# A change to a kernel

A Trainium2 kernel in raw Bass. Each change is traced through the code before it is run; then its result is given, and at the end why.

## The inputs

From the reference program:

~~~python
kernel_name = 'mk_decoder_postln_d1_seqx_r8_b4dd00'
~~~

The reference program's inputs, by name, type and shape:

~~~text
x: float32 [4, 256, 256]
ctx_1024: float32 [4, 256, 128]
L0_attn_wq: float32 [2048, 256]
L0_attn_wk: float32 [2048, 256]
L0_attn_wv: float32 [2048, 256]
L0_attn_wo: float32 [256, 2048]
L0_attn_q_norm_w: float32 [128]
L0_attn_k_norm_w: float32 [128]
L0_attn_rope_cos: float32 [256, 64]
L0_attn_rope_sin: float32 [256, 64]
L0_xattn_in_proj_w: float32 [256, 128]
L0_xattn_conv_w: float32 [256, 4]
L0_xattn_conv_b: float32 [256]
L0_xattn_x_proj_w: float32 [40, 256]
L0_xattn_dt_proj_w: float32 [256, 8]
L0_xattn_dt_proj_b: float32 [256]
L0_xattn_A_log: float32 [256, 16]
L0_xattn_D: float32 [256]
L0_ffn_gate_kernel: float32 [256, 8]
L0_ffn_wi_0: float32 [8, 256, 256]
L0_ffn_wi_1: float32 [8, 256, 256]
L0_ffn_wo: float32 [8, 256, 256]
~~~

## The kernel

This version passes the check below. Parts that the changes do not touch are left out, as marked.

~~~python
from contextlib import ExitStack
import numpy as np
import concourse.bass as bass
from concourse import mybir
ALU = mybir.AluOpType
ACT = mybir.ActivationFunctionType
F32 = mybir.dt.float32
F32R = mybir.dt.float32r
I32 = mybir.dt.int32
ds = bass.ds
P = 128
B, T, D = 4, 256, 256
N = B * T
NT = T // P
KD = D // P
HEADS, DH = 16, 128
G = 4
GROUPS = HEADS // G
GW = G * DH
DM, DI, DS, DC, DR = 128, 256, 16, 4, 8
NC = DI // P
E, M = 8, 256
KM = M // P
CAP = 50.0
RMS_EPS, LN_EPS = 1e-6, 1e-5
CAP_SCALE = DH ** -0.5 / CAP
MAGIC = float(0x5F3759DF)
HI, LO = 0, 1
K, Q, V = 0, 1, 2
FILLS = [(K, 0), (Q, 0), (K, 1), (Q, 1), (V, 0), (V, 1)]
NF = len(FILLS)
K_TURN, O_TURN, Q_TURN, Y_TURN, TURNS, EVACS, FIRST = 0, 2, 4, 6, 7, 6, 4
NEWTON = 3
CHAIN = 3 + 3 * NEWTON
def build(nc, xT, x, wkqv, woT, qw, kw, cosT, sinT, ctxT, in_projT, channels, x_projT,
          dt_projT, gate, experts, out):
    with ExitStack() as ctx:
        def sb(name, shape, dt=F32):
            return ctx.enter_context(nc.sbuf_tensor(name, shape, dt))
        def sem(name):
            return ctx.enter_context(nc.semaphore(name))
        bank = [ctx.enter_context(nc.psum_tensor(f"bank{i}", [P, 512], F32)) for i in range(8)]
        proj, turn, score = bank[0:2], bank[2:4], bank[4:6]
        pv_bank, bc_bank = bank[6], bank[7]
        ident = sb("ident", [P, P])
# ... lines 46 to 51 left out
        xhl = sb("xhl", [P, 2, KD, N], F32R)
# ... lines 53 to 66 left out
        rz = sb("rz", [P, 2, NT])
        o_s = sb("o_s", [P, NT, GW])
        oT = sb("oT", [P, G, T])
        y_acc = sb("y_acc", [P, B, NT, D])
        xn = sb("xn", [P, B, NT, D])
# ... lines 72 to 80 left out
        delta = sb("delta", [P, NC, N])
        du = sb("du", [P, NC, N])
        y_m = sb("y_m", [P, NC, N])
# ... lines 84 to 88 left out
        gate_s = sb("gate_s", [P, KD, E])
        bn = sb("bn", [P, B * NT, 6])
        mv = sb("mv", [P, B * NT, 2])
        ln_r = sb("ln_r", [P, B * NT])
        lx = sb("lx", [P, B * NT])
        lt = sb("lt", [P, B * NT])
        gl = sb("gl", [P, B * NT, E])
        rank = sb("rank", [P, E])
        g1 = sb("g1", [P, B * NT, E])
        g2 = sb("g2", [P, B * NT, E])
        oh1 = sb("oh1", [P, B * NT, E])
        cwt = sb("cwt", [P, B * NT, E])
        m1 = sb("m1", [P, B * NT])
        m2 = sb("m2", [P, B * NT])
        mr = sb("mr", [P, B * NT])
        w1 = sb("w1", [P, B * NT])
        w2 = sb("w2", [P, B * NT])
# ... lines 106 to 109 left out
        one_p = xn[:, :, :, :].rearrange("p b t d -> p (b t d)").rearrange("p (c n) -> p c n", c=NC)
        wq_raw = wraw[:, :].rearrange("p (x k n) -> p x k n", x=3, k=KD)
        wq_hl = whl[:, :, :].rearrange("p h (x k n) -> p h x k n", x=3, k=KD)
# ... lines 113 to 120 stand in the diff
        s_zeroed, s_inw, s_chan, s_small, s_x, s_tab, s_wo = (sem(n) for n in (
            "zeroed", "in_proj_loaded", "channels_loaded", "small_loaded", "x_loaded", "tables_loaded", "wo_loaded"))
        s_ctx = [sem(f"ctx_loaded{half}") for half in range(2)]
        s_wraw = [sem(f"raw_loaded{x}") for x in range(3)]
        s_xn = sem("xn_loaded")
        s_eraw = [sem(f"expert_loaded{p}") for p in range(2)]
# ... lines 127 to 134 left out
        s_whi, s_split = sem("w_high"), [sem(f"w_split{x}") for x in range(3)]
        s_proj, s_copied, s_squared, s_stat, s_scaled = (sem(n) for n in (
            "projected", "proj_copied", "squared", "norm_step", "q_scaled"))
        s_turned, s_evac, s_yadd, s_scores, s_tanh, s_exp, s_masked = (sem(n) for n in (
            "turned", "turn_copied", "y_added", "scored", "tanh_done", "exp_done", "masked"))
        s_pv, s_rz, s_onorm = sem("pv_done"), sem("z_inverted"), sem("o_normed")
# ... lines 141 to 152 stand in the diff
        @block.sync
        def _(sp):
            sp.dma_start(in_w[:, :], in_projT).then_inc(s_inw, 16)
            for half in range(2):
                at = slice(half * 512, (half + 1) * 512)
                sp.dma_start(ctx_s[:, at], ctxT[:, at]).then_inc(s_ctx[half], 16)
# ... lines 159 to 170 left out
            with sp.Fori(0, GROUPS - 1) as i:
                for x_ in range(3):
                    sp.wait_ge(s_split[x_], i + 1)
                    src = wkqv[ds(i + 1, 1), x_].rearrange("o (k p) n -> p (o k) n", p=P)
# ... lines 175 to 179 left out
            for e in range(2):
                sp.dma_start(wf_raw[:, e].rearrange("p m k n -> p (m k) n"),
                             experts[e].rearrange("(a p) n -> p a n", p=P)).then_inc(s_eraw[e], 16)
            with sp.Fori(0, E // 2 - 1) as i:
                for p in range(2):
# ... lines 185 to 195 stand in the diff
                for n, (s, m) in enumerate(pairs):
                    pe.matmul(dst, s[HI], m[HI], start=n == 0, stop=False)
                    pe.matmul(dst, s[HI], m[LO], start=False, stop=False)
                    last = pe.matmul(dst, s[LO], m[HI], start=False, stop=n == len(pairs) - 1)
                return last
# ... lines 201 to 285 left out
            def project_out(i, n):
                for t in range(NT):
                    for h in range(G):
                        w = wo_s[:, ds(i * G + h, 1), :].rearrange("p o n -> p (o n)")
# ... lines 290 to 296 stand in the diff
                evacs = U * EVACS + FIRST
                def ahead(f):
                    if f >= 2 and after:
                        fill(U + 1, (u + 1) % B, f, first if f == 4 else None)
                    if f < 2 and after2:
                        if f == 0 and u == 0:
# ... lines 303 to 309 stand in the diff
                values(U, u, 0)
# ... lines 311 to 316 left out
                if after:
                    pe.wait_ge(s_evac, evacs)
                    turn_k(U + 1, 0, n0 + K_TURN)
                    pe.wait_ge(s_yadd, U + 1)
                    turn_k(U + 1, 1, n0 + K_TURN + 1)
                ahead(5)
# ... lines 323 to 328 stand in the diff
                    pe.wait_ge(s_evac, evacs + (K_TURN + 2))
                    turn_o(U, 1, n0 + O_TURN + 1)
                else:
                    turn_o(U, 0, n0)
                    pe.wait_ge(s_yadd, U + 1)
                    turn_o(U, 1, n0 + 1)
                ahead(1)
                if after:
                    for t in range(NT):
# ... lines 338 to 347 stand in the diff
            pe.wait_ge(s_const, 1)
# ... lines 349 to 357 left out
            with pe.Fori(0, GROUPS - 1) as i:
# ... lines 359 to 410 stand in the diff
                    if not (last_pair and q == 3):
                        nq = (q + 1) % 4
# ... lines 413 to 419 stand in the diff
        def _(act):
            def copy_proj(U, par, f):
                part, t = FILLS[f]
                act.wait_ge(s_proj, U * NF + (f + 1))
# ... lines 424 to 508 left out
            def softcap(U, u, h):
                act.wait_ge(s_scores, U * 4 + (h + 1))
                act.activation(pT[:, h, 0:T], score[h % 2][:, 0:T], ACT.Tanh, scale=rs[:, u % 2, 0, h:h + 1])
                act.activation(pT[:, h, T:T + P], score[h % 2][:, T:T + P], ACT.Tanh,
                               scale=rs[:, u % 2, 2, h:h + 1]).then_inc(s_tanh, 1)
# ... lines 514 to 516 left out
            def decay(U, u, j):
                if u == 2 and j == 0:
                    act.wait_ge(s_delta, 2)
                act.wait_ge(s_scan, U * 4 + (j + 1))
                for c in range(NC):
# ... lines 522 to 528 stand in the diff
                    if f >= 2 and after:
                        copy_proj(U + 1, (u + 1) % 2, f)
                    if f < 2 and after2:
                        copy_proj(U + 2, u % 2, f)
                softcap(U, u, 0)
                exps(U, 0)
                softcap(U, u, 1)
                exps(U, 1)
                ahead(2)
                softcap(U, u, 2)
                exps(U, 2)
                ahead(3)
                decay(U, u, 1)
                softcap(U, u, 3)
                exps(U, 3)
                ahead(4)
                if after:
                    if u == B - 1:
                        act.wait_ge(s_fcur, i + 2)
                    copy_k(0, n0 + K_TURN, count + K_TURN)
                    copy_k(1, n0 + K_TURN + 1, count + (K_TURN + 1))
# ... lines 550 to 555 stand in the diff
                    copy_turned(oT, t, n0 + k, count + k)
                if after:
                    for t in range(NT):
                        copy_turned(qT, t, n0 + Q_TURN + t, count + (Q_TURN + t))
                ahead(1)
                if after:
# ... lines 562 to 567 stand in the diff
            copy_proj(1, 1, 0)
# ... lines 569 to 574 left out
            with act.Fori(0, GROUPS - 1) as i:
# ... lines 576 to 591 stand in the diff
            def high(S, par, m):
                act.wait_ge(s_h, S * 2 + (m + 1))
                act.activation(h_hl[par][:, HI, m, :], h32[:, par, m, :], ACT.Copy).then_inc(s_hhi, 1)
            def step(S, par):
                silu(S, 0)
# ... lines 597 to 609 stand in the diff
                for tap in range(1, DC):
                    for c in range(NC):
                        n = 2 * half + c
                        src = bank[2 + n][:, :].rearrange("p (b t) -> p b t", b=2)[:, :, 0:T - tap]
                        acc = y_m[:, c, half * 512:(half + 1) * 512].rearrange("p (b t) -> p b t", b=2)[:, :, tap:T]
# ... lines 615 to 644 left out
            def chain_steps(x, y, t, first, final, s, at):
                steps = [first]
                steps.append(lambda: dve.tensor_scalar(t.bitcast(I32), x.bitcast(I32), 1, None, ALU.logical_shift_right))
                steps.append(lambda: dve.tensor_scalar(y.bitcast(I32), t.bitcast(I32), -1.0, MAGIC, ALU.mult, ALU.add))
                for k in range(NEWTON):
                    dst = final if k == NEWTON - 1 else y
                    steps.append(lambda: dve.tensor_tensor(t, y, y, ALU.mult))
                    steps.append(lambda: dve.scalar_tensor_tensor(out=t, in0=t, scalar=-0.5, in1=x, op0=ALU.mult, op1=ALU.mult))
                    steps.append(lambda dst=dst: dve.scalar_tensor_tensor(out=dst, in0=t, scalar=1.5, in1=y, op0=ALU.add, op1=ALU.mult))
                for n, make in enumerate(steps):
                    if n:
                        dve.wait_ge(s, at + n)
                    make().then_inc(s, 1)
                    yield
            def norm_factors(U, par):
                c2 = CAP_SCALE ** 2
                def first():
                    dve.wait_ge(s_squared, U * 4 + 4)
                    dve.tensor_scalar(nx[:, 1::2, :], ss[:, 1::2, :], 1.0 / DH, RMS_EPS, ALU.mult, ALU.add)
                    return dve.tensor_scalar(nx[:, 0::2, :], ss[:, 0::2, :], 1.0 / (DH * c2), RMS_EPS / c2, ALU.mult, ALU.add)
                return chain_steps(nx[:, :, :], ny[:, :, :], nt[:, :, :], first, rs[:, par], s_stat, U * CHAIN)
            def run(steps, n=CHAIN):
                for _ in range(n):
                    next(steps, None)
# ... lines 669 to 727 left out
            def invert_z(U, h):
                dve.wait_ge(s_pv, U * 4 + (h + 1))
                z = pv_bank[:, :].rearrange("p (t c) -> p t c", t=NT)[:, :, DH:DH + 1]
                dve.reciprocal(rz[:, h % 2, :].rearrange("p (t o) -> p t o", o=1), z).then_inc(s_rz, 1)
            def norm_o(U, h):
                dve.wait_ge(s_rz, U * 4 + (h + 1))
# ... lines 734 to 740 stand in the diff
                    if f >= 2 and after:
                        squares_of(U + 1, f)
                    if f < 2 and after2:
                        squares_of(U + 2, f)
                def weights(part, at):
                    if splits and u == B - 2:
                        dve.wait_ge(s_copied, (U + 1) * NF + at)
                        if part == Q:
# ... lines 749 to 780 stand in the diff
                scan_in(U, u, 2)
                run(nf)
# ... lines 783 to 787 left out
                if splits and u == B - 1:
                    group_columns(i + 1)
# ... lines 790 to 795 stand in the diff
                                  turn[n_y % 2][:, :], ALU.add).then_inc(s_yadd, 1)
            dve.wait_ge(s_fac, 3)
            dve.tensor_scalar(f_cur[:, :], f_s[:, 0:G], 1.0, None, ALU.mult).then_inc(s_fcur, 1)
# ... lines 799 to 827 left out
            dve.wait_ge(s_du[0], 1)
# ... lines 829 to 939 stand in the diff
                dve.tensor_tensor(h32[:, par, m, :], sg[:, m, :], bank[2 * m + 1][:, :], ALU.mult).then_inc(s_h, 1)
            def low(S, par, m):
# ... lines 942 to 983 stand in the diff
            pool.memset(ident[:, :], 0.0)
# ... lines 985 to 1026 left out
            at = slice(512, N)
            pool.wait_ge(s_drop, 2)
            pool.tensor_tensor(du[:, :, at], du[:, :, at], one_p[:, :, at], ALU.subtract).then_inc(s_log1p[1], 1)
# ... lines 1030 to 1042 stand in the diff
                if more:
# ... lines 1044 to 1049 stand in the diff
            with pool.Fori(0, GROUPS - 1) as i:
# ... lines 1051 to 1057 stand in the diff
    a = {k.replace("L0_", ""): np.asarray(v) for k, v in inputs.items()}
# ... lines 1059 to 1093 left out
~~~

## The check

Each version is built for the chip and then run in the instruction-level simulator with its race detector on. The run must end, and the outputs must be finite and agree with the reference within bounds. A version can fail by a data race, a semaphore race, a deadlock, NaN or inf, wrong values, a read of memory that it has not written, or a refusal by the build. The simulator fills memory that was never written with NaN and refuses most reads of bytes that still belong to an earlier tile. The race detector takes semaphore waits and drains, with what follows from them, as order. Queue order serves between TensorE's matmuls and transposes, except in the row-tile case below; on another engine it does not order a compute instruction's write after an earlier compute instruction's read, whatever the distance. It also counts as data races, when nothing orders them, two engines on one PSUM bank and 32-partition quadrant, reads included; two matmuls from different row tiles of one tiling mode into one bank and quadrant; and two Pool instructions in which different Q7 cores both read or both write the same 16 partitions, the cores being counted from each operand's start partition. A wait on an engine's compute instruction covers its earlier compute instructions. Most reads of SBUF or PSUM bytes last written under another tensor's name are refused, padding included.

## Change 1, to the kernel above

~~~diff
--- before.py
+++ after.py
@@ -113,8 +113,8 @@
         wf_raw = wraw[:, :].rearrange("p (s m k n) -> p s m k n", s=2, m=3, k=KD)
         wf_hl = whl[:, :, :].rearrange("p h (s m k n) -> p h s m k n", s=2, m=3, k=KD)
         x2T = u_s
-        tanh_s = delta[:, :, :].rearrange("p c n -> p (c n)").rearrange("p (b t d) -> p b t d", b=B, t=NT)
-        gated = du[:, :, :].rearrange("p c n -> p (c n)").rearrange("p (b c l) -> p b c l", b=B, c=NC)
+        gate_in = delta
+        gated = du
         sg = dA[:, :, :, :].rearrange("p s c t -> p s (c t)")
         h_hl = [xd_hl[:, :, :].rearrange("p h (m n) -> p h m n", m=KM), h_odd[:, :, :, :]]
         h32 = qk[:, :, :].rearrange("p (r m) n -> p r m n", r=2)
@@ -141,12 +141,15 @@
         s_fcur, s_ystart = sem("score_factors"), sem("y_started")
         s_cur, s_bc, s_bcfree, s_dA, s_dbu, s_scan, s_ysum = (sem(n) for n in (
             "group_columns", "bc_spread", "bc_used", "dA_ready", "dbu_ready", "scanned", "y_summed"))
-        s_mid, s_tg, s_gt, s_x2, s_x2T, s_x2c, s_logit, s_ge = (sem(n) for n in (
-            "mid_step", "tanh_gate", "gated_turned", "x2_ready", "x2_turned", "x2_copied", "logits", "gate_exp"))
+        s_radd, s_mid, s_gate, s_gt, s_tg, s_x2, s_x2T, s_x2c, s_logit = (sem(n) for n in (
+            "x_added", "x1_ready", "gate_ready", "gated", "gated_turned", "x2_ready", "x2_turned", "x2_copied", "logits"))
+        s_a, s_b, s_c = ([sem(f"{n}{b}") for b in range(B)] for n in ("norm1_step", "norm2_step", "norm3_step"))
+        s_gd, s_ge, s_rank = sem("logit_gap"), sem("gap_exp"), sem("rank_made")
+        s_route = [sem(f"router_step{half}") for half in range(2)]
         s_x2hi, s_x2hl, s_ehi, s_esplit = sem("x2_high"), sem("x2_split"), sem("expert_high"), sem("expert_split")
         s_h0, s_h1, s_sg, s_h, s_hhi, s_hlo, s_out, s_outfree = (sem(n) for n in (
             "h0_done", "h1_done", "silu_done", "h_ready", "h_high", "h_low", "out_done", "out_added"))
-        s_store, s_fin, s_own = sem("stored"), sem("normed"), sem("dve_step")
+        s_store, s_fin = sem("stored"), sem("normed")
         block = ctx.enter_context(nc.Block())
         def bcast(ap, shape):
             return ap.broadcast_to(shape)
@@ -185,11 +188,10 @@
                     sp.wait_ge(s_esplit, i * 2 + (p + 1))
                     src = experts[ds(i * 2 + (2 + p), 1)].rearrange("o (a p) n -> p (o a) n", p=P)
                     sp.dma_start(wf_raw[:, p].rearrange("p m k n -> p (m k) n"), src).then_inc(s_eraw[p], 16)
-            for half in range(2):
-                sp.wait_ge(s_fin, half + 1)
-                sp.dma_start(out.rearrange("(b t p) d -> p b t d", p=P, t=NT)[:, 2 * half:2 * half + 2],
-                             xn[:, 2 * half:2 * half + 2]).then_inc(s_store, 16)
-            sp.wait_ge(s_store, 32)
+            for b in range(B):
+                sp.wait_ge(s_fin, b + 1)
+                sp.dma_start(out.rearrange("(b t p) d -> p b t d", p=P, t=NT)[:, b], xn[:, b]).then_inc(s_store, 16)
+            sp.wait_ge(s_store, 16 * B)
         @block.tensor
         def _(pe):
             def three_pass(dst, pairs):
@@ -290,7 +292,51 @@
                         last = pe.matmul(turn[n % 2][:, t * D:(t + 1) * D], oT[:, h, t * P:(t + 1) * P], w,
                                          start=h == 0, stop=h == G - 1)
                 last.then_inc(s_turned, 1)
-            def unit(i, u, after, after2):
+            gate_bank, x2_bank = [score[0], score[0], score[0], pv_bank], [score[1], proj[1], bc_bank, bc_bank]
+            logit_bank = [score[1], pv_bank]
+            def turn_gated(b):
+                pe.wait_ge(s_gt, b + 1)
+                for l in range(NT):
+                    for c in range(NC):
+                        last = pe.transpose(gate_bank[b][:, l * DI + c * P:l * DI + (c + 1) * P],
+                                            gated[:, c, b * T + l * P:b * T + (l + 1) * P], ident[:, :])
+                last.then_inc(s_tg, 1)
+            def turn_x2(b):
+                pe.wait_ge(s_x2, b + 1)
+                for k in range(KD):
+                    for t in range(NT):
+                        last = pe.transpose(x2_bank[b][:, k * T + t * P:k * T + (t + 1) * P],
+                                            xn[:, b, t, k * P:(k + 1) * P], ident[:, :])
+                last.then_inc(s_x2T, 1)
+            def logits(half):
+                pe.wait_ge(s_x2c, 2 * half + 2)
+                for n in range(4 * half, 4 * half + 4):
+                    for k in range(KD):
+                        last = pe.matmul(logit_bank[half][:, n * E:(n + 1) * E], x2T[:, k, n * P:(n + 1) * P],
+                                         gate_s[:, k, :], start=k == 0, stop=k == KD - 1)
+                last.then_inc(s_logit, 1)
+            def hidden(S, e, slot, half, ms=range(KM)):
+                if half == 0:
+                    pe.wait_ge(s_esplit, e + 1)
+                for m in ms:
+                    if not (isinstance(S, int) and S == 0):
+                        pe.wait_ge(s_h, S * 2 + (m - 1))
+                    for w, s_done in ((0, s_h0), (1, s_h1)):
+                        pairs = [((wf_hl[:, HI, slot, w, k, m * P:(m + 1) * P], wf_hl[:, LO, slot, w, k, m * P:(m + 1) * P]),
+                                  (xhl[:, HI, k, half * 512:(half + 1) * 512], xhl[:, LO, k, half * 512:(half + 1) * 512]))
+                                 for k in range(KD)]
+                        three_pass(bank[2 * m + w][:, :], pairs).then_inc(s_done, 1)
+            def down(S, slot, par):
+                pe.wait_ge(s_hlo, S * 2 + 2)
+                for r in range(2):
+                    pe.wait_ge(s_outfree, S * 2 + (r + 1))
+                    for t in range(2):
+                        at = (2 * r + t) * P
+                        pairs = [((h_hl[par][:, HI, m, at:at + P], h_hl[par][:, LO, m, at:at + P]),
+                                  (wf_hl[:, HI, slot, 2, m, :], wf_hl[:, LO, slot, 2, m, :])) for m in range(KM)]
+                        last = three_pass(bank[4 + r][:, t * D:(t + 1) * D], pairs)
+                    last.then_inc(s_out, 1)
+            def unit(i, u, after, after2, ending=False):
                 U = i * B + u
                 first, second = (i + 1 if u == B - 1 else None), (i + 1 if u == B - 2 else None)
                 n0 = TURNS * u
@@ -303,7 +349,11 @@
                             pe.wait_ge(s_xsplit, 2 * KD)
                         fill(U + 2, (u + 2) % B, f, second)
                 spread(U, i, u, 0)
+                if ending and u >= 2:
+                    pe.wait_ge(s_b[u - 2], 1)
                 scores(U, 0)
+                if ending and u == 3:
+                    pe.wait_ge(s_x2hi, 1)
                 scores(U, 1)
                 ahead(2)
                 scores(U, 2)
@@ -323,6 +373,9 @@
                 values(U, u, 3)
                 spread(U, i, u, 2)
                 ahead(0)
+                if ending and u == 3:
+                    pe.wait_ge(s_copied, U * NF + NF)
+                    turn_x2(1)
                 if after:
                     pe.wait_ge(s_evac, evacs + (K_TURN + 1))
                     turn_o(U, 0, n0 + O_TURN)
@@ -338,10 +391,16 @@
                         pe.wait_ge(s_evac, evacs + (O_TURN + t + 1))
                         turn_q(U + 1, t, n0 + Q_TURN + t)
                 spread(U, i, u, 3)
+                if ending and u >= 1:
+                    pe.wait_ge(s_tanh, U * 4 + 4)
+                    if u == 2:
+                        turn_x2(0)
+                    turn_gated(u - 1)
                 if after:
                     pe.wait_ge(s_evac, evacs + (Q_TURN + 1))
                     project_out(i, n0 + Y_TURN)
                 else:
+                    logits(0)
                     pe.wait_ge(s_evac, evacs + 2)
                     project_out(i, n0 + 2)
             pe.wait_ge(s_z, 1)
@@ -359,52 +418,26 @@
                 for u in range(B):
                     unit(i, u, True, True)
             for u in range(B):
-                unit(GROUPS - 1, u, u < B - 1, u < B - 2)
-            for b in range(B):
-                pe.wait_ge(s_gt, b + 1)
-                for l in range(NT):
-                    for c in range(NC):
-                        last = pe.transpose(bank[b % 4][:, l * DI + c * P:l * DI + (c + 1) * P],
-                                            gated[:, b, c, l * P:(l + 1) * P], ident[:, :])
-                last.then_inc(s_tg, 1)
-            for b in range(B):
-                pe.wait_ge(s_x2, b + 1)
-                for k in range(KD):
-                    for t in range(NT):
-                        last = pe.transpose(bank[b % 4][:, k * T + t * P:k * T + (t + 1) * P],
-                                            xn[:, b, t, k * P:(k + 1) * P], ident[:, :])
-                last.then_inc(s_x2T, 1)
-            for b in range(B):
-                pe.wait_ge(s_x2c, b + 1)
-                for t in range(NT):
-                    at = b * T + t * P
-                    for k in range(KD):
-                        last = pe.matmul(bank[7][:, (b * NT + t) * E:(b * NT + t + 1) * E], x2T[:, k, at:at + P],
-                                         gate_s[:, k, :], start=k == 0, stop=k == KD - 1)
-            last.then_inc(s_logit, 1)
-            def hidden(S, e, slot, half):
-                if half == 0:
-                    pe.wait_ge(s_esplit, e + 1)
-                for m in range(KM):
-                    if not (isinstance(S, int) and S == 0):
-                        pe.wait_ge(s_h, S * 2 + (m - 1))
-                    for w, s_done in ((0, s_h0), (1, s_h1)):
-                        pairs = [((wf_hl[:, HI, slot, w, k, m * P:(m + 1) * P], wf_hl[:, LO, slot, w, k, m * P:(m + 1) * P]),
-                                  (xhl[:, HI, k, half * 512:(half + 1) * 512], xhl[:, LO, k, half * 512:(half + 1) * 512]))
-                                 for k in range(KD)]
-                        three_pass(bank[2 * m + w][:, :], pairs).then_inc(s_done, 1)
-            def down(S, slot, par):
-                pe.wait_ge(s_hlo, S * 2 + 2)
-                for r in range(2):
-                    pe.wait_ge(s_outfree, S * 2 + (r + 1))
-                    for t in range(2):
-                        at = (2 * r + t) * P
-                        pairs = [((h_hl[par][:, HI, m, at:at + P], h_hl[par][:, LO, m, at:at + P]),
-                                  (wf_hl[:, HI, slot, 2, m, :], wf_hl[:, LO, slot, 2, m, :])) for m in range(KM)]
-                        last = three_pass(bank[4 + r][:, t * D:(t + 1) * D], pairs)
-                    last.then_inc(s_out, 1)
+                unit(GROUPS - 1, u, u < B - 1, u < B - 2, True)
+            pe.wait_ge(s_x2hl, 2)
+            hidden(0, 0, 0, 0, [0])
+            pe.wait_ge(s_yadd, GROUPS * B + 1)
+            hidden(0, 0, 0, 0, [1])
+            pe.wait_ge(s_bcfree, GROUPS * B * 4 + 1)
+            hidden(1, 1, 1, 0)
+            turn_x2(2)
+            turn_gated(3)
+            down(0, 0, 0)
+            down(1, 1, 1)
+            pe.wait_ge(s_x2hi, 3)
+            turn_x2(3)
+            logits(1)
             pe.wait_ge(s_x2hl, B)
-            hidden(0, 0, 0, 0)
+            hidden(2, 0, 0, 1)
+            down(2, 0, 0)
+            hidden(3, 1, 1, 1)
+            hidden(4, 2, 0, 0)
+            down(3, 1, 1)
             def experts_pair(i, last_pair):
                 for q in range(4):
                     S = i * 4 + q
@@ -413,7 +446,7 @@
                         e = i * 2 + ((q + 1) // 2)
                         hidden(S + 1, e, nq // 2, nq % 2)
                     down(S, q // 2, q % 2)
-            with pe.Fori(0, E // 2 - 1) as i:
+            with pe.Fori(1, E // 2 - 1) as i:
                 experts_pair(i, False)
             experts_pair(E // 2 - 1, True)
         @block.scalar
@@ -522,7 +555,21 @@
                     last = act.activation(dA[:, j % 2, c, :], delta[:, c, u * T:(u + 1) * T], ACT.Exp,
                                           scale=a_cur[:, c, j:j + 1])
                 last.then_inc(s_dA, 1)
-            def unit(i, u, after, after2):
+            x2_bank = [score[1], proj[1], bc_bank, bc_bank]
+            def gate(b):
+                act.wait_ge(s_mid, b + 1)
+                act.activation(gate_in[:, :, b * T:(b + 1) * T], y_acc[:, b], ACT.Silu).then_inc(s_gate, 1)
+            def copy_x2(b):
+                at = slice(b * T, (b + 1) * T)
+                src = x2_bank[b][:, :].rearrange("p (k t) -> p k t", k=KD)
+                act.wait_ge(s_x2T, b + 1)
+                act.activation(x2T[:, :, at], src, ACT.Copy).then_inc(s_x2c, 1)
+                act.activation(xhl[:, HI, :, at], src, ACT.Copy).then_inc(s_x2hi, 1)
+            def gap_exp(half):
+                n = slice(4 * half, 4 * half + 4)
+                act.wait_ge(s_gd, half + 1)
+                act.activation(w1[:, n], m2[:, n], ACT.Exp).then_inc(s_ge, 1)
+            def unit(i, u, after, after2, ending=False):
                 U = i * B + u
                 n0, count = TURNS * u, U * TURNS + FIRST
                 def ahead(f):
@@ -550,6 +597,10 @@
                 decay(U, u, 2)
                 ahead(5)
                 decay(U, u, 3)
+                if ending and u >= 1:
+                    gate(u - 1)
+                if ending and u == 3:
+                    copy_x2(1)
                 ahead(0)
                 for t in range(NT):
                     k = (O_TURN if after else 0) + t
@@ -562,6 +613,8 @@
                     if u == B - 1:
                         act.wait_ge(s_cur, i + 2)
                     decay(U + 1, (u + 1) % B, 0)
+                if ending and u == 2:
+                    copy_x2(0)
             act.wait_ge(s_fcur, 1)
             for t in range(NT):
                 copy_k(t, t, t)
@@ -576,16 +629,7 @@
                 for u in range(B):
                     unit(i, u, True, True)
             for u in range(B):
-                unit(GROUPS - 1, u, u < B - 1, u < B - 2)
-            for b in range(B):
-                act.wait_ge(s_mid, b + 1)
-                act.activation(tanh_s[:, b], y_acc[:, b], ACT.Tanh, scale=0.5).then_inc(s_tanh, 1)
-            for b in range(B):
-                act.wait_ge(s_x2T, b + 1)
-                act.activation(x2T[:, :, b * T:(b + 1) * T], bank[b % 4][:, :].rearrange("p (k t) -> p k t", k=KD),
-                               ACT.Copy).then_inc(s_x2c, 1)
-            act.wait_ge(s_ge, 1)
-            act.activation(w1[:, :], m2[:, :], ACT.Exp).then_inc(s_ge, 1)
+                unit(GROUPS - 1, u, u < B - 1, u < B - 2, True)
             def silu(S, m):
                 act.wait_ge(s_h0, S * 2 + (m + 1))
                 act.activation(sg[:, m, :], bank[2 * m][:, :], ACT.Silu).then_inc(s_sg, 1)
@@ -597,13 +641,32 @@
                 silu(S, 1)
                 high(S, par, 0)
                 high(S, par, 1)
-            with act.Fori(0, E // 2) as i:
+            gap_exp(0)
+            act.wait_ge(s_scan, GROUPS * B * 4 + 2)
+            silu(0, 0)
+            silu(0, 1)
+            high(0, 0, 0)
+            high(0, 0, 1)
+            gate(3)
+            silu(1, 0)
+            silu(1, 1)
+            copy_x2(2)
+            high(1, 1, 0)
+            high(1, 1, 1)
+            copy_x2(3)
+            gap_exp(1)
+            step(2, 0)
+            step(3, 1)
+            with act.Fori(1, E // 2) as i:
                 for q in range(4):
                     step(i * 4 + q, q % 2)
         @block.vector
         def _(dve):
             dve.memset(xp_w[:, :, :], 0.0)
             dve.memset(dt_w[:, :], 0.0).then_inc(s_zeroed, 1)
+            for e in range(E):
+                last = dve.memset(rank[:, e:e + 1], float(E - e))
+            last.then_inc(s_rank, 1)
             dve.memset(rz[:, :, :], 0.0).then_inc(s_scan, 2)
             dve.wait_ge(s_chan, 16)
             for half in range(2):
@@ -734,7 +797,102 @@
                 o = pv_bank[:, :].rearrange("p (t c) -> p t c", t=NT)[:, :, 0:DH]
                 dve.tensor_tensor(o_s[:, :, h * DH:(h + 1) * DH], o,
                                   bcast(rz[:, h % 2, :].rearrange("p (t o) -> p t o", o=1), [P, NT, DH]), ALU.mult).then_inc(s_onorm, 1)
-            def unit(i, u, after, after2, splits):
+            def layer_norm(buf, b, s_step, at, s_done):
+                n = slice(NT * b, NT * (b + 1))
+                if at:
+                    dve.wait_ge(s_step, at)
+                for t in range(NT):
+                    last = dve.bn_stats(bn[:, NT * b + t, :], buf[:, b, t, :])
+                last.then_inc(s_step, 1)
+                yield
+                dve.wait_ge(s_step, at + 1)
+                for t in range(NT):
+                    last = dve.bn_aggr(mv[:, NT * b + t, :], bn[:, NT * b + t, :])
+                last.then_inc(s_step, 1)
+                yield
+                def first():
+                    dve.wait_ge(s_step, at + 2)
+                    return dve.tensor_scalar(lx[:, n], mv[:, n, 1], LN_EPS, None, ALU.add)
+                yield from chain_steps(lx[:, n], ln_r[:, n], lt[:, n], first, ln_r[:, n], s_step, at + 2)
+                dve.wait_ge(s_step, at + 2 + CHAIN)
+                for t in range(NT):
+                    m = NT * b + t
+                    last = dve.tensor_scalar(buf[:, b, t, :], buf[:, b, t, :], mv[:, m, 0:1], ln_r[:, m:m + 1],
+                                             ALU.subtract, ALU.mult)
+                last.then_inc(s_done, 1)
+                yield
+            def make_x1(b):
+                dve.wait_ge(s_radd, b + 1)
+                yield from layer_norm(y_acc, b, s_a[b], 0, s_mid)
+            def make_x2(b):
+                src = (pv_bank if b == 3 else score[0])[:, :].rearrange("p (t d) -> p t d", t=NT)
+                dve.wait_ge(s_tg, b + 1)
+                dve.tensor_tensor(xn[:, b], y_acc[:, b], src, ALU.add).then_inc(s_b[b], 1)
+                yield
+                yield from layer_norm(xn, b, s_b[b], 1, s_x2)
+            AX = mybir.AxisListType.X
+            def router(half):
+                n, NTL, done = slice(4 * half, 4 * half + 4), 4, s_route[half]
+                a, o1, r1, r2, c = gl[:, n, :], oh1[:, n, :], g1[:, n, :], g2[:, n, :], cwt[:, n, :]
+                b1, b2, br, v1, v2 = m1[:, n], m2[:, n], mr[:, n], w1[:, n], w2[:, n]
+                src = (pv_bank if half else score[1])[:, 4 * half * E:(4 * half + 4) * E]
+                rank_w = bcast(rank[:, :].rearrange("p (o e) -> p o e", o=1), [P, NTL, E])
+                def wide(col):
+                    return bcast(col.rearrange("p (n o) -> p n o", o=1), [P, NTL, E])
+                dve.wait_ge(s_rank, 1)
+                dve.wait_ge(s_logit, half + 1)
+                steps = [
+                    lambda: dve.tensor_copy(a, src.rearrange("p (n e) -> p n e", e=E)),
+                    lambda: dve.tensor_reduce(b1, a, AX, ALU.max),
+                    lambda: dve.tensor_tensor(r1, a, wide(b1), ALU.is_equal),
+                    lambda: dve.tensor_tensor(r1, r1, rank_w, ALU.mult),
+                    lambda: dve.tensor_reduce(br, r1, AX, ALU.max),
+                    lambda: dve.tensor_tensor(o1, r1, wide(br), ALU.is_equal),
+                    lambda: dve.scalar_tensor_tensor(out=a, in0=o1, scalar=-3.0e38, in1=a, op0=ALU.mult, op1=ALU.add),
+                    lambda: dve.tensor_reduce(b2, a, AX, ALU.max),
+                    lambda: dve.tensor_tensor(r2, a, wide(b2), ALU.is_equal),
+                ]
+                for k, make in enumerate(steps):
+                    if k:
+                        dve.wait_ge(done, k)
+                    make().then_inc(done, 1)
+                    yield
+                at = len(steps)
+                dve.wait_ge(done, at)
+                dve.tensor_tensor(b2, b2, b1, ALU.subtract).then_inc(s_gd, 1)
+                dve.tensor_tensor(r2, r2, rank_w, ALU.mult).then_inc(done, 1)
+                yield
+                dve.wait_ge(done, at + 1)
+                dve.tensor_reduce(br, r2, AX, ALU.max).then_inc(done, 1)
+                yield
+                dve.wait_ge(done, at + 2)
+                dve.tensor_tensor(r2, r2, wide(br), ALU.is_equal).then_inc(done, 1)
+                yield
+                dve.wait_ge(s_ge, half + 1)
+                dve.tensor_scalar(v2, v1, 1.0, None, ALU.add).then_inc(done, 1)
+                yield
+                dve.wait_ge(done, at + 4)
+                dve.reciprocal(v2, v2).then_inc(done, 1)
+                yield
+                dve.wait_ge(done, at + 5)
+                dve.tensor_tensor(v1, v1, v2, ALU.mult).then_inc(done, 1)
+                dve.tensor_tensor(o1, o1, wide(v2), ALU.mult).then_inc(done, 1)
+                yield
+                dve.wait_ge(done, at + 6)
+                dve.tensor_tensor(r2, r2, wide(v1), ALU.mult).then_inc(done, 1)
+                yield
+                dve.wait_ge(done, at + 8)
+                dve.tensor_tensor(c, o1, r2, ALU.add).then_inc(done, 1)
+                yield
+            ROUTED = 18
+            def expert_high(p, times):
+                dve.wait_ge(s_eraw[p], times * 16)
+                dve.tensor_copy(wf_hl[:, HI, p], wf_raw[:, p]).then_inc(s_ehi, 1)
+            def mix(*streams):
+                streams = list(streams)
+                while streams:
+                    streams = [g for g in streams if next(g, g) is not g]
+            def unit(i, u, after, after2, splits, early=(), late=()):
                 U = i * B + u
                 nf = norm_factors(U + 1, (u + 1) % 2) if after else iter(())
                 def ahead(f):
@@ -749,32 +907,49 @@
                             split(i + 1, part)
                         else:
                             split_high(i + 1, part)
+                def beside(streams, n=1):
+                    for g in streams:
+                        run(g, n)
                 scan_in(U, u, 0)
+                beside(early)
                 scan(U, 0)
+                beside(early)
                 if splits and u == B - 1:
                     dve.wait_ge(s_evac, U * EVACS + FIRST)
                     dve.tensor_scalar(f_cur[:, :], f_s[:, ds(i * G + G, G)], 1.0, None, ALU.mult).then_inc(s_fcur, 1)
                 scan_out(U, 0)
+                beside(early)
                 invert_z(U, 0)
                 ahead(2)
+                beside(early)
                 norm_o(U, 0)
+                beside(early)
                 weights(K, 3)
                 ahead(3)
                 invert_z(U, 1)
                 run(nf, 1)
+                beside(early)
                 norm_o(U, 1)
                 run(nf, 1)
+                beside(early)
                 scan_in(U, u, 1)
                 run(nf, 1)
+                beside(early)
                 scan(U, 1)
                 run(nf, 1)
+                beside(early)
                 invert_z(U, 2)
                 run(nf, 1)
+                beside(early)
                 norm_o(U, 2)
+                beside(early)
                 scan_out(U, 1)
-                run(nf, 5)
+                for _ in range(5):
+                    run(nf, 1)
+                    beside(early)
                 invert_z(U, 3)
                 run(nf, 1)
+                beside(early)
                 norm_o(U, 3)
                 weights(Q, 4)
                 run(nf, 1)
@@ -790,6 +965,11 @@
                 scan_out(U, 3)
                 weights(V, 6)
                 ahead(1)
+                if not after2 and u == B - 2:
+                    dve.wait_ge(s_copied, (U + 1) * NF + NF)
+                    expert_high(0, 1)
+                    expert_high(1, 1)
+                beside(late, 3)
                 n_y = TURNS * u + (Y_TURN if after else 2)
                 dve.wait_ge(s_turned, U * TURNS + (FIRST + (Y_TURN if after else 2) + 1))
                 dve.tensor_tensor(y_acc[:, u].rearrange("p t d -> p (t d)"), y_acc[:, u].rearrange("p t d -> p (t d)"),
@@ -829,111 +1009,11 @@
             with dve.Fori(0, GROUPS - 1) as i:
                 for u in range(B):
                     unit(i, u, True, True, True)
+            x1, x2 = [make_x1(b) for b in range(B)], [make_x2(b) for b in range(B)]
             for u in range(B):
-                unit(GROUPS - 1, u, u < B - 1, u < B - 2, False)
-            own = [0]
-            def mark(ins):
-                own[0] += 1
-                ins.then_inc(s_own, 1)
-            def seen():
-                dve.wait_ge(s_own, own[0])
-            def inverse_std(lo, hi):
-                n = slice(lo, hi)
-                at = own[0]
-                steps = chain_steps(lx[:, n], ln_r[:, n], lt[:, n],
-                                    lambda: dve.tensor_scalar(lx[:, n], mv[:, n, 1], LN_EPS, None, ALU.add),
-                                    ln_r[:, n], s_own, at)
-                run(steps)
-                own[0] += CHAIN
-            def layer_norm(buf, tiles):
-                for n in tiles:
-                    last = dve.bn_stats(bn[:, n, :], buf[:, n // NT, n % NT, :])
-                mark(last)
-                seen()
-                for n in tiles:
-                    last = dve.bn_aggr(mv[:, n, :], bn[:, n, :])
-                mark(last)
-                seen()
-                inverse_std(tiles[0], tiles[-1] + 1)
-                seen()
-            def normalise(buf, n):
-                t = buf[:, n // NT, n % NT, :]
-                return dve.tensor_scalar(t, t, mv[:, n, 0:1], ln_r[:, n:n + 1], ALU.subtract, ALU.mult)
-            tiles = list(range(B * NT))
-            dve.wait_ge(s_xn, 16)
-            dve.wait_ge(s_yadd, GROUPS * B + 1)
-            for b in range(B):
-                last = dve.tensor_tensor(y_acc[:, b], y_acc[:, b], xn[:, b], ALU.add)
-            mark(last)
-            seen()
-            layer_norm(y_acc, tiles)
-            for b in range(B):
-                normalise(y_acc, 2 * b)
-                normalise(y_acc, 2 * b + 1).then_inc(s_mid, 1)
-            dve.wait_ge(s_ysum, GROUPS * B * 4 + 2)
-            for b in range(B):
-                dve.wait_ge(s_tanh, GROUPS * B * 4 + b + 1)
-                mark(dve.scalar_tensor_tensor(out=tanh_s[:, b], in0=tanh_s[:, b], scalar=1.0, in1=y_acc[:, b],
-                                              op0=ALU.add, op1=ALU.mult))
-                seen()
-                dve.scalar_tensor_tensor(out=gated[:, b], in0=y_m[:, :, b * T:(b + 1) * T], scalar=0.5, in1=tanh_s[:, b],
-                                         op0=ALU.mult, op1=ALU.mult).then_inc(s_gt, 1)
-            for b in range(B):
-                dve.wait_ge(s_tg, b + 1)
-                last = dve.tensor_tensor(xn[:, b], y_acc[:, b], bank[b % 4][:, :].rearrange("p (t d) -> p t d", t=NT), ALU.add)
-            mark(last)
-            seen()
-            layer_norm(xn, tiles)
-            for b in range(B):
-                normalise(xn, 2 * b)
-                normalise(xn, 2 * b + 1).then_inc(s_x2, 1)
-            for b in range(B):
-                at = slice(b * T, (b + 1) * T)
-                dve.wait_ge(s_x2c, b + 1)
-                dve.tensor_copy(xhl[:, HI, :, at], x2T[:, :, at]).then_inc(s_x2hi, 1)
-                dve.wait_ge(s_x2hi, b + 1)
-                dve.tensor_tensor(xhl[:, LO, :, at], x2T[:, :, at], xhl[:, HI, :, at].bitcast(F32), ALU.subtract).then_inc(s_x2hl, 1)
-            def split_expert(e_plus, p, times):
-                dve.wait_ge(s_eraw[p], times * 16)
-                dve.tensor_copy(wf_hl[:, HI, p], wf_raw[:, p]).then_inc(s_ehi, 1)
-                dve.wait_ge(s_ehi, e_plus)
-                dve.tensor_tensor(wf_hl[:, LO, p], wf_raw[:, p], wf_hl[:, HI, p].bitcast(F32), ALU.subtract).then_inc(s_esplit, 1)
-            split_expert(1, 0, 1)
-            split_expert(2, 1, 1)
-            for e in range(E):
-                last = dve.memset(rank[:, e:e + 1], float(E - e))
-            mark(last)
-            dve.wait_ge(s_logit, 1)
-            NTL = B * NT
-            def wide(col):
-                return bcast(col[:, :].rearrange("p (n o) -> p n o", o=1), [P, NTL, E])
-            rank_w = bcast(rank[:, :].rearrange("p (o e) -> p o e", o=1), [P, NTL, E])
-            AX = mybir.AxisListType.X
-            def do(ins):
-                mark(ins)
-                seen()
-            do(dve.tensor_copy(gl[:, :, :], bank[7][:, 0:NTL * E].rearrange("p (n e) -> p n e", e=E)))
-            do(dve.tensor_reduce(m1[:, :], gl[:, :, :], AX, ALU.max))
-            do(dve.tensor_tensor(g1[:, :, :], gl[:, :, :], wide(m1), ALU.is_equal))
-            do(dve.tensor_tensor(g1[:, :, :], g1[:, :, :], rank_w, ALU.mult))
-            do(dve.tensor_reduce(mr[:, :], g1[:, :, :], AX, ALU.max))
-            do(dve.tensor_tensor(oh1[:, :, :], g1[:, :, :], wide(mr), ALU.is_equal))
-            do(dve.scalar_tensor_tensor(out=gl[:, :, :], in0=oh1[:, :, :], scalar=-3.0e38, in1=gl[:, :, :], op0=ALU.mult, op1=ALU.add))
-            do(dve.tensor_reduce(m2[:, :], gl[:, :, :], AX, ALU.max))
-            do(dve.tensor_tensor(g2[:, :, :], gl[:, :, :], wide(m2), ALU.is_equal))
-            dve.tensor_tensor(m2[:, :], m2[:, :], m1[:, :], ALU.subtract).then_inc(s_ge, 1)
-            do(dve.tensor_tensor(g2[:, :, :], g2[:, :, :], rank_w, ALU.mult))
-            do(dve.tensor_reduce(mr[:, :], g2[:, :, :], AX, ALU.max))
-            do(dve.tensor_tensor(g2[:, :, :], g2[:, :, :], wide(mr), ALU.is_equal))
-            dve.wait_ge(s_ge, 2)
-            do(dve.tensor_scalar(w2[:, :], w1[:, :], 1.0, None, ALU.add))
-            do(dve.reciprocal(w2[:, :], w2[:, :]))
-            do(dve.tensor_tensor(w1[:, :], w1[:, :], w2[:, :], ALU.mult))
-            do(dve.tensor_tensor(g2[:, :, :], g2[:, :, :], wide(w1), ALU.mult))
-            do(dve.tensor_tensor(oh1[:, :, :], oh1[:, :, :], wide(w2), ALU.mult))
-            mark(dve.tensor_tensor(cwt[:, :, :], oh1[:, :, :], g2[:, :, :], ALU.add))
-            seen()
-            dve.memset(lt[:, 0:1], 0.0).then_inc(s_outfree, 2)
+                unit(GROUPS - 1, u, u < B - 1, u < B - 2, False,
+                     early=([x2[u - 2]] if u >= 2 else []) + ([x1[u - 1]] if u >= 1 else []),
+                     late=[x2[u - 1]] if u >= 1 else [])
             def make_h(S, par, m):
                 dve.wait_ge(s_sg, S * 2 + (m + 1))
                 dve.wait_ge(s_h1, S * 2 + (m + 1))
@@ -942,42 +1022,80 @@
                 dve.wait_ge(s_hhi, S * 2 + (m + 1))
                 dve.tensor_tensor(h_hl[par][:, LO, m, :], h32[:, par, m, :], h_hl[par][:, HI, m, :].bitcast(F32),
                                   ALU.subtract).then_inc(s_hlo, 1)
+            def add_row(S, half, e, r):
+                dve.wait_ge(s_out, S * 2 + (r + 1))
+                for t in range(2):
+                    n = half * 4 + 2 * r + t
+                    acc = xn[:, n // NT, n % NT, :]
+                    w = cwt[:, n, ds(e, 1)]
+                    last = dve.scalar_tensor_tensor(out=acc, in0=bank[4 + r][:, t * D:(t + 1) * D], scalar=w, in1=acc,
+                                                    op0=ALU.mult, op1=ALU.add)
+                last.then_inc(s_outfree, 1)
             def add_out(S, half, e):
                 for r in range(2):
-                    dve.wait_ge(s_out, S * 2 + (r + 1))
-                    for t in range(2):
-                        n = half * 4 + 2 * r + t
-                        acc = xn[:, n // NT, n % NT, :]
-                        w = cwt[:, n, ds(e, 1)]
-                        last = dve.scalar_tensor_tensor(out=acc, in0=bank[4 + r][:, t * D:(t + 1) * D], scalar=w, in1=acc,
-                                                        op0=ALU.mult, op1=ALU.add)
-                    last.then_inc(s_outfree, 1)
+                    add_row(S, half, e, r)
             def make(S, par):
                 make_h(S, par, 0)
                 make_h(S, par, 1)
                 low(S, par, 0)
                 low(S, par, 1)
-            make(0, 0)
+            def make_steps(S, par):
+                for m in range(KM):
+                    make_h(S, par, m)
+                    yield
+                for m in range(KM):
+                    low(S, par, m)
+                    yield
+            def add_steps(S, half, e):
+                for r in range(2):
+                    add_row(S, half, e, r)
+                    yield
+            r0, r1 = router(0), router(1)
+            for _ in range(5):
+                run(x2[2], 1)
+                run(r0, 1)
+            for _ in range(8):
+                for g in (x1[3], x2[2], r0):
+                    run(g, 1)
+            mix(x1[3], x2[2], r0, make_steps(0, 0))
+            dve.wait_ge(s_route[0], ROUTED)
+            dve.memset(rz[:, :, :], 0.0).then_inc(s_outfree, 2)
+            m1_, a0 = make_steps(1, 1), add_steps(0, 0, 0)
+            run(m1_, 2)
+            run(x2[3], 1)
+            mix(x2[3], m1_, a0)
+            add_out(1, 0, 1)
+            mix(r1)
+            dve.wait_ge(s_route[1], ROUTED)
+            make(2, 0)
+            add_out(2, 1, 0)
+            expert_high(0, 2)
+            make(3, 1)
+            make(4, 0)
+            add_out(3, 1, 1)
+            expert_high(1, 2)
             def experts_pair(i, last_pair):
                 for q in range(4):
                     S = i * 4 + q
                     if not (last_pair and q == 3):
                         make(S + 1, (q + 1) % 2)
-                    add_out(S, q % 2, i * 2 + q // 2)
+                        add_out(S, q % 2, i * 2 + q // 2)
                     if q % 2 == 1 and not last_pair:
-                        p = q // 2
-                        split_expert(i * 2 + (3 + p), p, i + 2)
-            with dve.Fori(0, E // 2 - 1) as i:
+                        expert_high(q // 2, i + 2)
+            with dve.Fori(1, E // 2 - 1) as i:
                 experts_pair(i, False)
             experts_pair(E // 2 - 1, True)
-            for half in range(2):
-                t4 = tiles[4 * half:4 * half + 4]
-                if half == 0:
-                    dve.wait_ge(s_outfree, 2 * 2 * E + 2)
-                layer_norm(xn, t4)
-                for n in t4:
-                    last = normalise(xn, n)
-                last.then_inc(s_fin, 1)
+            def last_out(r):
+                add_row(2 * E - 1, 1, E - 1, r)
+                yield
+                dve.wait_ge(s_outfree, 2 * (2 * E - 1) + 2 + (r + 1))
+                yield from layer_norm(xn, 2 + r, s_c[2 + r], 0, s_fin)
+            dve.wait_ge(s_outfree, 2 * (2 * E - 1) + 2)
+            x3 = [layer_norm(xn, b, s_c[b], 0, s_fin) for b in range(2)]
+            for _ in range(3):
+                run(x3[0], 1)
+                run(x3[1], 1)
+            mix(*x3, last_out(0), last_out(1))
         @block.gpsimd
         def _(pool):
             pool.memset(y_acc[:, :, :, :], 0.0).then_inc(s_yadd, 1)
@@ -1030,13 +1148,35 @@
             pool.memset(pool_mark[:, :], 0.0).then_inc(s_ysum, 2)
             pool.wait_ge(s_delta, 2)
             pool.tensor_tensor(du[:, :, at], delta[:, :, at], u_s[:, :, at], ALU.mult).then_inc(s_du[1], 1)
-            def unit(i, u, more, splits):
+            def add_x(b):
+                pool.wait_ge(s_xn, 16)
+                pool.wait_ge(s_yadd, (GROUPS - 1) * B + b + 2)
+                pool.tensor_tensor(y_acc[:, b], y_acc[:, b], xn[:, b], ALU.add).then_inc(s_radd, 1)
+            def gate_y(b):
+                at = slice(b * T, (b + 1) * T)
+                pool.wait_ge(s_gate, b + 1)
+                pool.wait_ge(s_ysum, ((GROUPS - 1) * B + b) * 4 + 6)
+                pool.tensor_tensor(gated[:, :, at], y_m[:, :, at], gate_in[:, :, at], ALU.mult).then_inc(s_gt, 1)
+            def low_x2(b):
+                at = slice(b * T, (b + 1) * T)
+                pool.wait_ge(s_x2hi, b + 1)
+                pool.wait_ge(s_x2c, b + 1)
+                pool.tensor_tensor(xhl[:, LO, :, at], x2T[:, :, at], xhl[:, HI, :, at].bitcast(F32), ALU.subtract).then_inc(s_x2hl, 1)
+            def low_expert(e, p):
+                pool.wait_ge(s_ehi, e + 1)
+                pool.tensor_tensor(wf_hl[:, LO, p], wf_raw[:, p], wf_hl[:, HI, p].bitcast(F32), ALU.subtract).then_inc(s_esplit, 1)
+            def unit(i, u, more, splits, ending=False):
                 U = i * B + u
+                if ending and u >= 1:
+                    add_x(u - 1)
                 mask(U, 0)
                 mask(U, 1)
                 sum_y(U, u, 0)
                 mask(U, 2)
                 mask(U, 3)
+                if ending and u == 3:
+                    low_x2(0)
+                    low_expert(0, 0)
                 if splits and u == B - 2:
                     split_low(i + 1, K)
                 sum_y(U, u, 1)
@@ -1044,6 +1184,8 @@
                     scale_q(U + 1, (u + 1) % 2, 0)
                     scale_q(U + 1, (u + 1) % 2, 1)
                 sum_y(U, u, 2)
+                if ending and u >= 1:
+                    gate_y(u - 1)
                 sum_y(U, u, 3)
                 if splits and u == B - 2:
                     split_low(i + 1, V)
@@ -1051,7 +1193,16 @@
                 for u in range(B):
                     unit(i, u, True, True)
             for u in range(B):
-                unit(GROUPS - 1, u, u < B - 1, False)
+                unit(GROUPS - 1, u, u < B - 1, False, True)
+            low_x2(1)
+            add_x(3)
+            low_expert(1, 1)
+            gate_y(3)
+            low_x2(2)
+            low_x2(3)
+            with pool.Fori(1, E // 2) as i:
+                for p in range(2):
+                    low_expert(i * 2 + p, p)
 def kernel(**inputs):
     import concourse.bacc as _bacc
     from concourse.bass_utils import run_bass_kernel_spmd as _run
~~~

### Trace

1. Hunks in order.
 - Aliases: `gate_in = delta`, `gated = du`.
 - Semaphores: `s_radd`, `s_gate`, per-batch `s_a/s_b/s_c`, `s_gd`, `s_rank`, `s_route`; `s_own` goes.
 - SP: four stores on `s_fin`.
 - PE: transposes into `score`, `proj[1]`, `pv_bank`, `bc_bank`; logits in halves; steps S=0..4 peeled; loops start at 1.
 - ACT: `gate`, `copy_x2` inside the ending units and after them, `gap_exp` after them; peeled steps.
 - DVE: norms and router become generators, the norms partly run inside units, the router after them; expert low split moves to Pool.
 - Pool: `add_x`, `gate_y`, `low_x2`, `low_expert`.

2. Does `gated` keep its meaning? Formerly it was 0.5·y_m·(tanh(x/2)+1)·x; now it is y_m·Silu(x), which is equal. The old index `[b, c, l]` matched `y_acc[:, b, t, d]` with c=t, l=d. The new `gate_in[:, c, b*T+l]` from `y_acc[:, b]` has shape [128,2,256] on both sides, and `turn_gated` reads `gated[:, c, b*T + l*P:...]`. Values agree.

3. Who still reads `delta` and `du` when they are overwritten? ACT's `decay` reads batch u of `delta`. `gate(b)` waits `s_mid >= b+1`; the DVE scan for that batch had consumed `s_dA` before `make_x1(b)` ended, so the older read is ordered. `gate_y(b)` waits `s_ysum` (12+b)·4+6: two initial marks plus 4·(13+b) sums gives the same 54+4b, hence all four states of that batch are finished.

4. x added on Pool: `add_x(b)` waits `s_yadd` 12+b+2. The memset gives 1 and units 0..12+b give 13+b, total 14+b. This is exact. `make_x1` waits `s_radd` b+1, and that also orders `make_x2`'s later write of `xn[:, b]` after Pool's read.

5. Do generators finish in time? x1 has 1+1+12+1 = 15 yields (CHAIN is 12). x2 has 16. The `beside(early)` calls in a unit number 17. x2[0]: 3 late in u=1, then 13 early in u=2. x2[1]: 3 late in u=2, 13 early in u=3. x2[2]: 3 late in u=3, then 5+8 in the tail. Each finishes before a DVE instruction that depends on its result further round the engines.

6. Is there a cycle in unit 3? PE `turn_x2(1)` needs `s_x2` 2 (DVE early). ACT runs `gate(2)` (needs x1[2], early), then `copy_x2(1)`. Pool runs `low_x2(0)` (ACT, end of unit 2) and `low_expert(0, 0)` (`s_ehi` 1, end of DVE unit 2), then `gate_y(2)`. PE `turn_gated(2)` needs `s_gt` 3. DVE late x2[2] needs `s_tg` 3. `logits(0)` needs `s_x2c` 2. Every edge points back to work already queued earlier. No cycle in the printed waits.

7. Banks in the ending units. `score[0]` takes `turn_gated` after `s_tanh` U·4+4, so every softcap read is over. The next unit's `scores(U, 0)` waits `s_b[u-2]` 1, which is DVE's read. `score[1]` takes `turn_x2(0)` in unit 2; `scores(U, 1)` in unit 3 waits `s_x2hi` 1, ACT's second read. `proj[1]` takes `turn_x2(1)` after `s_copied` 96.

8. Banks in the tail. `hidden(0,...,[0])` uses banks 0,1: `s_x2hl` 2 implies both reads of `proj[1]`. m=1 uses banks 2,3 after `s_yadd` 17. `bc_bank` follows `s_bcfree` 65; the increments are in lines left out, so whether 65 is reached (one initial mark plus 64) cannot be confirmed. `turn_x2(3)` waits `s_x2hi` 3. `pv_bank` gets gated 3, then logits after `s_x2` 4, which implies DVE's read. `down(0)` waits `s_outfree`, raised by the memset behind `s_route[0]` 18, after the reads of `score[0]` and `score[1]`.

9. Router count: nine steps, r2·rank 10, reduce 11, equal 12, add 13, reciprocal 14, two products 15 and 16, r2 17, sum 18 = `ROUTED`. The waits at+4=13, at+5=14, at+6=15 and at+8=17 each name the producer. `m2 - m1` signals `s_gd`, ACT writes w1, `s_ge` gates its reading. Half slices are disjoint.

10. Tail deadlock? DVE: x1[3] needs Pool `add_x(3)`, placed after `low_x2(1)`. `make_steps(0,0)` needs ACT silu, needing hidden(0). `hidden(1,1,1,0)` needs `s_esplit` 2, from `low_expert(1,1)`, which precedes `gate_y(3)` on Pool. x2[3] needs `s_tg` 4, which PE issues after hidden(1). `a0` needs `s_out` 1, after `s_outfree` 2. `down(1)` needs `s_hlo` 4: ACT `high(1,1,*)` follows `copy_x2(2)`, which PE feeds before `down(0)`. `logits(1)` needs `copy_x2(3)`; `gap_exp(1)` follows. It runs through.

11. Steps 2 to 4: `hidden(2)` waits `s_h` 3 and 4; `down(2)` waits `s_outfree` 5 and 6, given by `add_out(1,0,1)`. `expert_high(0,2)` overwrites slot 0 after `add_out(2,1,0)`, hence after expert 0's last down. `hidden(4,2,0,0)` waits `s_esplit` 3, Pool's loop e=2. In the loop i=1, q=1 calls `expert_high(0,3)` for expert 4 after `add_out(5,1,2)`; PE's q=3 gives e=4. Pool's loop covers e=2..7, and SP's three trips load 2..7.

12. Scratch reuse: `sg` lies on `dA`; `silu(0,0)` waits `s_scan` 66 = 2+64, all scans. `sg` is reused per step, but hidden(S, m) waits for `make_h(S-1, m)`. `h32` on `qk` and `h_hl` on `xd_hl` are written only after hidden, which PE issues behind all its earlier readers. `x2T` is `u_s`, now written at the end of unit 2: the printed reader is the early `du` product; others would stand in lines left out. `xhl` is overwritten after every fill was copied (96). wraw's reload follows SP waits partly left out; `expert_high` waits `s_eraw` and `s_copied` 96.

13. Ending: `s_outfree` 2·15+2 = 32 covers S=0..14 (30 rows + 2). `last_out(r)` waits 33+r, its own row, batch 2+r. `s_fin` rises in batch order because `mix` serves x3[0], x3[1], then the last rows, with x3 three steps ahead. SP's `s_fin` b+1 therefore names the right batch.

14. Operands: Pool touches only SBUF (`xn`, `y_m`, `xhl`, `wf_hl`); `low_expert` subtracts into F32R as DVE did. Each DVE instruction has at most one PSUM input; the Trainium skill states that limit. The `rank` memsets precede their read through `s_rank`.

15. Weighing: no fault appears in the printed lines. The riskiest new access is `turn_gated` writing `score[0]` between units, closed by `pe.wait_ge(s_b[u - 2], 1)` and `pe.wait_ge(s_tanh, U * 4 + 4)`. What remains open is the unseen `s_bcfree` count and readers of `u_s`. A pass is forecast.

Verdict before the run: it passes the check (chance of passing: 77 in 100).

### Result

The version passed the check.

## Why change 1 passed

A near version failed with a data race:

~~~text
RaceCondition: Single-core race (core 0)
READ(xn) without proper synchronization with prior op WRITE(xn) which is DVE instruction #1511, but this READ is only synchronized with DVE instructions through #1508.
Prior Instruction I-5059 : DVE TensorScalarPtr wait:S[out_done]>=29 out=[dt.float32@xn_set:[[2048, 128], [1, 256]]] in=[dt.float32@bank4_set:[[512, 128], [1, 256]], dt.float32@cwt_set+7:[[64, 128], [1, 1]], dt.float32@xn_set:[[2048, 128], [1, 256]]] op0=AluOpType.mult reverse0=False op1=AluOpType.add reverse1=False apply_transpose=False is_tensor_scalar_addr=False is_scalar_tensor_tensor=True is_tensor_tensor_scan=False negate_second_output=False 
[cut]
~~~

From that version to this one:

~~~diff
--- before.py
+++ after.py
@@ -1089,5 +1089,7 @@
                 add_row(2 * E - 1, 1, E - 1, r)
                 yield
+                dve.wait_ge(s_outfree, 2 * (2 * E - 1) + 2 + (r + 1))
                 yield from layer_norm(xn, 2 + r, s_c[2 + r], 0, s_fin)
+            dve.wait_ge(s_outfree, 2 * (2 * E - 1) + 2)
             x3 = [layer_norm(xn, b, s_c[b], 0, s_fin) for b in range(2)]
             for _ in range(3):
~~~

The easiest place to break is the end of the DVE queue. In `layer_norm`, `if at:` skips the opening wait when `at` is 0, so `bn_stats` on `buf[:, b, t, :]` has no wait of its own after `add_row` wrote `xn`. The line that keeps batches 0 and 1 right is `dve.wait_ge(s_outfree, 2 * (2 * E - 1) + 2)`: 2·15+2 = 32, the 2 from the memset plus 30 rows of steps 0 to 14. Batches 2 and 3 get 33 and 34 from `2 * (2 * E - 1) + 2 + (r + 1)`.

The near version lacks both lines. Its message names a write waiting `out_done` >= 29, with `bank4` and `cwt` column 7: S·2+1 = 29 gives S=14, expert 7, r=0, and the `xn` address without an offset is tile 0. That write belongs to the first missing wait's cover, 32. The reader is cut; it is likely the first `bn_stats` of batch 0. Order only through #1508 fits the wait in `low(15, 1)`, likely.

The rule, a write seen by a later DVE read needs a wait or an explicit drain, stands in the check's text; the message reports such a pair as not synchronized, and the Trainium skill says that VectorE's own DRAIN after each op does not make it safe. The starting kernel had it as `dve.wait_ge(s_outfree, 2 * 2 * E + 2)`, that is 34.

On a chip. No chip run of this version is shown, and a pass in the simulator leaves that open.

The trace in hindsight. The forecast was right. Step 13 decided it: "2·15+2 = 32 covers S=0..14" is the true count, and "33+r" is right too. It did not say that these waits replace the missing opening wait of `layer_norm` with `at` 0, and step 15 named `turn_gated` as the riskiest access instead.

Recounted: 17 early calls, `s_yadd` 14+b, `s_ysum` 54+4b, `ROUTED` 18, `s_copied` 96.

Step 8 (`s_bcfree` 65) and step 12 (readers of `u_s`, the reload of `wraw`) rested on left-out lines; the pass settles them for the simulator only.

To carry over. When a DVE tail is rebuilt from generators whose first wait is conditional, check that each first read of a buffer the same engine accumulated into has a semaphore wait whose count reaches at least the last write to those bytes, or an explicit drain between the two.
